# A change to a kernel

A Trainium2 kernel in Tile for eight cores. Each change is traced through the code before it is run; then its result is given, and at the end why.

## The inputs

From the reference program:

~~~python
kernel_name = 'mk_seq_postln_d2_jaxref_r8_37ae21'
~~~

The reference program's inputs, by name, type and shape, before any split over the cores:

~~~text
L0_attn_x: bfloat16 [4, 1024, 128]
L0_attn_t: bfloat16 [512, 128]
L0_ffn_w_shared_in: bfloat16 [128, 256]
L0_ffn_w_shared_out: bfloat16 [128, 128]
L0_ffn_w1_shared: bfloat16 [128, 256]
L0_ffn_w2: bfloat16 [8, 128, 128]
L0_ffn_w_gate: bfloat16 [128, 8]
L0_ffn_gate_bias: bfloat16 [8]
L1_attn_phazor: bfloat16 [128, 2]
L1_attn_phazor_init: bfloat16 [128, 2]
L1_attn_last_conv_re: bfloat16 [128]
L1_attn_last_conv_im: bfloat16 [128]
L1_ffn_w_shared_in: bfloat16 [128, 256]
L1_ffn_w_shared_out: bfloat16 [128, 128]
L1_ffn_w1_shared: bfloat16 [128, 256]
L1_ffn_w2: bfloat16 [8, 128, 128]
L1_ffn_w_gate: bfloat16 [128, 8]
L1_ffn_gate_bias: bfloat16 [8]
~~~

## The kernel

This version passes the check below. Lines that stand in the diff are not repeated here, as marked.

~~~python
import concourse.bass as bass
from concourse import mybir
from concourse.replica_groups import get_dma_mask_from_physical, logical_to_physical_core_id, PhysicalAddress
bf16 = mybir.dt.bfloat16
f16 = mybir.dt.float16
f32 = mybir.dt.float32
Alu = mybir.AluOpType
Act = mybir.ActivationFunctionType
X_AX = mybir.AxisListType.X
SH = ("core_a", "core_b", "hbm")
EPS = 1e-5
def input_shard_spec():
    return {"L0_attn_x": (None, None, SH), "L0_attn_t": (None, SH)}
def kernel(tc, ins, outs):
    from contextlib import ExitStack
    with ExitStack() as st:
        _body(tc, ins, outs, st)
def _body(tc, ins, outs, st):
    nc = tc.nc
    out = outs[0]
    V, A, Gp, PE = nc.vector, nc.scalar, nc.gpsimd, nc.tensor
    cst = st.enter_context(tc.sbuf_pool(name="cst", bufs=1))
    wk = st.enter_context(tc.sbuf_pool(name="wk", bufs=2))
    dr = st.enter_context(tc.tile_pool(name="dr", bufs=1, space=bass.MemoryType.DRAM))
    ps = st.enter_context(tc.psum_pool(name="ps", bufs=1))
    def bank(name, tag, bufs, dt=f32):
# ... lines 27 to 33 stand in the diff
    def warm(dst, n):
        for _ in range(n):
            PE.matmul(dst, ident[:], wsrc, start=True, stop=True)
    st.enter_context(
        tc.manual_schedule(
            engines={mybir.EngineType.PE, mybir.EngineType.Activation, mybir.EngineType.DVE, mybir.EngineType.Pool}
        )
    )
    x_in, t_in = ins["L0_attn_x"], ins["L0_attn_t"]
    X = cst.tile([128, 4, 8, 16], bf16, name="X")
    TT = cst.tile([128, 640, 16], bf16, name="TT")
    tpad = dr.tile([256, 16], bf16, name="tpad")
    zt = cst.tile([128, 16], bf16, name="zt")
    praw = cst.tile([128, 6], bf16, name="praw")
    V.memset(zt[:], 0.0)
    def skew_ap(base, row0, nrows):
        a = base[row0 : row0 + 1, :]
        return bass.AP(a.tensor, a.offset, [[16, 64], [1, nrows * 16]])
    def flat(t):
        return t.rearrange("p u c -> p (u c)")
    W = []
    for L in ("L0_ffn", "L1_ffn"):
        d = {}
        d["win"] = cst.tile([128, 256], bf16, name=L + "win")
        d["w1"] = cst.tile([128, 256], bf16, name=L + "w1")
# ... lines 59 to 64 stand in the diff
        q.dma_start(out=d["wg"][:], in_=ins[L + "_w_gate"][:, :])
        q.dma_start(out=d["w1"][:], in_=ins[L + "_w1_shared"][:, :])
        q.dma_start(out=d["win"][:], in_=ins[L + "_w_shared_in"][:, :])
        q.dma_start(out=d["gb"][:], in_=ins[L + "_gate_bias"][:].unsqueeze(0))
        q.dma_start(out=d["wout"][:], in_=ins[L + "_w_shared_out"][:, :])
    def load_w2(q, L, d):
        q.dma_start(out=d["w2"][:], in_=ins[L + "_w2"][:, :, :].rearrange("e h c -> h e c"))
    scr = cst.tile([128, 1], f32, name="scr")
    A.activation(out=scr[:], in_=zt[:, 0:1], func=Act.Exp)
    nc.sync.dma_start(out=X[:].rearrange("p b i c -> p (b i) c"), in_=x_in[:, :, :].rearrange("b (i j) c -> j (b i) c", j=128))
    nc.scalar.dma_start(out=praw[:, 0:2], in_=ins["L1_attn_phazor"][:, :])
    nc.scalar.dma_start(out=tpad[192:256, :], in_=t_in[0:64, :])
    nc.scalar.dma_start(out=tpad[64:192, :], in_=zt[:])
    nc.scalar.dma_start(out=tpad[0:64, :], in_=t_in[448:512, :])
    for u0, n in ((192, 128), (128, 64), (320, 128), (448, 128)):
        nc.sync.dma_start(out=flat(TT[0:64, u0 : u0 + n, :]), in_=skew_ap(t_in, u0 - 127, n))
    nc.sync.dma_start(out=flat(TT[0:64, 64:128, :]), in_=skew_ap(tpad, 129, 64))
    nc.sync.dma_start(out=flat(TT[0:64, 576:640, :]), in_=skew_ap(tpad, 1, 64))
    load_w2(nc.sync, "L0_ffn", W[0])
    load_small(nc.sync, "L0_ffn", W[0])
    nc.sync.dma_start(out=praw[:, 2:4], in_=ins["L1_attn_phazor_init"][:, :])
    nc.sync.dma_start(out=praw[:, 4:5], in_=ins["L1_attn_last_conv_re"][:].unsqueeze(1))
    nc.sync.dma_start(out=praw[:, 5:6], in_=ins["L1_attn_last_conv_im"][:].unsqueeze(1))
    flip = cst.tile([128, 128], bf16, name="flip")
    identb = cst.tile([128, 128], bf16, name="identb")
    ident = cst.tile([128, 128], f16, name="ident")
    wsrc = X[:].rearrange("p b i c -> p (b i c)")[:, 0:224]
    eps = cst.tile([128, 1], f32, name="eps")
    half = cst.tile([128, 1], f32, name="half")
    mone = cst.tile([128, 1], f32, name="mone")
    nhalf = cst.tile([128, 1], f32, name="nhalf")
    ones = cst.tile([1, 128], bf16, name="ones")
    iota = cst.tile([128, 512], f32, name="iota")
    for t, base, step in ((flip, -127, 1), (identb, 0, -1)):
        Gp.memset(t[:], 0.0)
# ... lines 100 to 105 stand in the diff
    Gp.memset(eps[:], EPS)
    Gp.memset(ones[:], 1.0)
    a2s = cst.tile([128, 8, 64], f16, name="a2s")
    a2d = cst.tile([128, 8, 4, 16], f16, name="a2d")
    Kall = cst.tile([128, 9, 2], f32, name="Kall")
    Ks = cst.tile([128, 2], f32, name="Ks")
    fin = cst.tile([128, 8, 4, 128], bf16, name="fin")
    x4 = fin[:, 0]
    cc = st.enter_context(tc.collective(replica_groups=[list(range(8))], shared_outs=[a2d[:], Kall[:, 1:9, :], fin[:, 1:8]], sems=6))
    s_a2a, s_k, *s_f = cc.sems
    Gp.tensor_copy(ident[:], identb[:])
    Gp.iota(iota[:], pattern=[[1, 512]], base=0, channel_multiplier=0, allow_small_or_imprecise_dtypes=True)
    sel = cst.tile([128, 8, 2], f32, name="sel")
    Gp.memset(sel[:], 0.0)
    Gp.memset(sel[:, 0:8:2, 0:1], 1.0)
    Gp.memset(sel[:, 1:8:2, 1:2], 1.0)
    pf = cst.tile([128, 6], f32, name="pf")
    sm = cst.tile([128, 48], f32, name="sm")
    UB = cst.tile([128, 3, 17], f32, name="UB")
    UA = cst.tile([128, 3, 33], f32, name="UA")
    rt = cst.tile([128, 512], f16, name="rt")
    r511 = cst.tile([128, 1], f32, name="r511")
    tmp = cst.tile([128, 2, 16], f32, name="tmp")
    msel = cst.tile([128, 2], f32, name="msel")
    def col(i, n=1):
        return sm[:, i : i + n]
    def stt(o, a, s, b, op0=Alu.mult, op1=Alu.add):
        return V.scalar_tensor_tensor(out=o, in0=a, scalar=s, in1=b, op0=op0, op1=op1)
    def ts(o, a, s, op=Alu.mult):
        return V.tensor_scalar(out=o, in0=a, scalar1=s, scalar2=None, op0=op)
    def table_head():
        V.tensor_copy(pf[:, 0:2], praw[:, 0:2])
        V.memset(UB[:, 0:3, 0:1], 0.0)
        V.tensor_mul(col(8, 2), pf[:, 0:2], pf[:, 0:2])
        V.memset(UA[:, 0:3, 0:1], 0.0)
        V.tensor_add(col(0), col(8), col(9))
        V.memset(UB[:, 1, 0:1], 1.0)
        V.memset(UA[:, 1, 0:1], 1.0)
        Gp.tensor_tensor(out=col(1), in0=col(0), in1=half[:], op=Alu.pow)
    def table_base1():
        ts(col(3), col(1), -1.0)
        V.reciprocal(col(2), col(1))
        A.activation(out=col(6), in_=col(1), func=Act.Exp, scale=-1.0)
        A.activation(out=rt[:], in_=iota[:], func=Act.Exp, scale=col(3))
        A.activation(out=r511[:], in_=iota[:, 511:512], func=Act.Exp, scale=col(3))
    def table_base2():
        ts(UB[:, 1:3, 1], pf[:, 0:2], col(2))
    def power_step(P, k):
        ts(tmp[:, :, 0:k], P[:, 1:3, 1 : k + 1], P[:, 1, k : k + 1])
        h = (k + 1) // 2
        ts(P[:, 0, k - h + 1 : k + 1], P[:, 2, k - h + 1 : k + 1], -1.0)
        stt(P[:, 1:3, k + 1 : 2 * k + 1], P[:, 0:2, 1 : k + 1], P[:, 2, k : k + 1], tmp[:, :, 0:k])
    tq = cst.tile([128, 2, 2, 16], f32, name="tq")
    def pool_step(k):
        b = [128, 2, k]
        h = k // 2
        Gp.tensor_mul(UA[:, 0, h + 1 : k + 1], UA[:, 2, h + 1 : k + 1], mone[:].to_broadcast([128, k - h]))
# ... lines 163 to 173 stand in the diff
            identb[:],
            X[:, :, :, c0 : c0 + n].rearrange("p b i c -> p (b i) c"),
            start=True,
            stop=False,
            skip_group_check=True,
        )
    def conv_copy(d):
        hi = 128 * d + 128 if d < 4 else 576
        V.tensor_copy(flat(TT[64:128, 128 * d : hi, :]), flat(TT[0:64, 128 * d + 64 : hi + 64, :]))
    def conv_mm(d, last=False, part=(0, 1)):
        for c0, n, pc in (pcs[q] for q in part):
            for c in range(n):
                PE.matmul(
                    pc.rearrange("p (c b i) -> p c b i", c=n, b=4)[:, c, :, d:8],
                    TT[:, 128 * d : 128 + 128 * d, c0 + c],
                    XF[:, :, 0 : 8 - d, c0 + c],
                    start=False,
                    stop=(last and c == n - 1),
                    skip_group_check=True,
                )
    V.memset(TT[0:64, 0:64, :], 0.0)
    V.memset(TT[64:128, 576:640, :], 0.0)
    pid = nc.vector.partition_id()
    V.tensor_copy(msel[:], sel[:, bass.ds(pid, 1), :].rearrange("p a b -> p (a b)"))
    xfv = XF[:].rearrange("p b i c -> p (b i c)")
    A.copy(xfv, pxf[:])
    table_head()
    conv_copy(1)
    conv_mm(1)
    table_base1()
    table_base2()
    conv_copy(2)
    conv_mm(2)
    power_step(UB, 1)
    conv_copy(3)
    conv_mm(3)
    conv_copy(0)
    conv_mm(0)
    power_step(UB, 2)
    conv_copy(4)
    conv_mm(4, True)
    power_step(UB, 4)
    power_step(UB, 8)
    V.tensor_copy(UA[:, 1:3, 1], UB[:, 1:3, 16])
    ts(UB[:, 0, 9:17], UB[:, 2, 9:17], -1.0)
    for k in (1, 2, 4):
        power_step(UA, k)
# ... lines 221 to 226 stand in the diff
    cc.wait_inc(s_a2a, inc, acquire=[a2d[:]])
    A.activation(out=scr[:], in_=eps[:], func=Act.Sqrt)
    for nm in ("w2", "wg", "w1", "win", "gb", "wout"):
        t = W[1][nm]
        Gp.memset(t[:, 0, 0:1] if nm == "w2" else t[:, 0:1], 0.0)
    load_w2(nc.sync, "L1_ffn", W[1])
    load_small(nc.sync, "L1_ffn", W[1])
    CS = cst.tile([128, 2, 512], f16, name="CS")
    PQ = cst.tile([128, 2, 512], f16, name="PQ")
    E = cst.tile([128, 2, 512], f16, name="E")
    M = cst.tile([128, 2, 2, 256], f32, name="M")
    def table_half(h):
        def v(t):
            return t.rearrange("p k (a b) -> p k a b", b=16)
        tk = slice(256 * h, 256 * h + 256)
        ar, ai = (UA[:, k, 16 * h : 16 * h + 16].unsqueeze(2).to_broadcast([128, 16, 16]) for k in (1, 2))
        ops = []
        for k in range(2):
            br, bi = (UB[:, k + q, 0:16].unsqueeze(1).to_broadcast([128, 16, 16]) for q in (1, 0))
            ops += [
                lambda k=k, br=br: Gp.tensor_mul(v(M[:, 0])[:, k], ar, br),
                lambda k=k, bi=bi: Gp.tensor_mul(v(M[:, 1])[:, k], ai, bi),
                lambda k=k: Gp.tensor_add(CS[:, k, tk], M[:, 0, k, :], M[:, 1, k, :]),
            ]
        return ops
    def table_e(k, eng):
        eng.tensor_mul(E[:, k, :], CS[:, k, :], rt[:])
    phr, phim = pf[:, 2:3], pf[:, 3:4]
    Dg = cst.tile([128, 3, 128], f16, name="Dg")
    def table_dg():
        return [lambda k=k, c=c: A.activation(out=Dg[:, k, :], in_=ident[:], func=Act.Copy, scale=c) for k, c in enumerate((phr, phim))]
    def table_pq():
        qs = []
        for k in range(2):
            q = big("pq")
            PE.matmul(q[:], Dg[:, 0, :], CS[:, k, :], start=True, stop=False)
            PE.matmul(q[:], Dg[:, 1 if k else 2, :], CS[:, 1 - k, :], start=False, stop=True)
            qs.append(q)
        return qs
    lam, ll, l512, t512, Ak, Bk = col(12, 3), col(16, 2), col(20, 3), col(24, 3), col(28, 2), col(30, 2)
    KM = cst.tile([128, 2, 2], f32, name="KM")
    KT = cst.tile([128, 2, 3], f32, name="KT")
    def neg(o, a):
        Gp.tensor_mul(o, a, mone[:].to_broadcast([128, o.shape[1]]))
    def cmul(o, p, wr, wi, t):
        ts(col(t, 2), p[:, 1:3], wr)
        stt(o, p[:, 0:2], wi, col(t, 2))
    def pcmul(o, p, wr, wi, t):
        Gp.tensor_mul(col(t, 2), p[:, 1:3], wr.to_broadcast([128, 2]))
        Gp.tensor_mul(col(t + 2, 2), p[:, 0:2], wi.to_broadcast([128, 2]))
        Gp.tensor_add(o, col(t, 2), col(t + 2, 2))
    def table_l():
        Gp.tensor_mul(lam, UB[:, 0:3, 1], col(6).to_broadcast([128, 3]))
        Gp.tensor_mul(t512, UA[:, 0:3, 32], col(6).to_broadcast([128, 3]))
    def table_s():
        pcmul(ll, lam, pf[:, 4:5], pf[:, 5:6], 32)
        Gp.tensor_mul(l512, t512, r511[:].to_broadcast([128, 3]))
        pcmul(Ak, t512, phr, phim, 36)
    def table_k():
        even, odd = msel[:, 0:1], msel[:, 1:2]
        pcmul(Bk, l512, ll[:, 0:1], ll[:, 1:2], 40)
        Gp.tensor_mul(KM[:, 0, 0:2], Ak, even.to_broadcast([128, 2]))
        neg(KM[:, 1, 0:1], KM[:, 0, 1:2])
        Gp.tensor_copy(KM[:, 1, 1:2], KM[:, 0, 0:1])
        neg(ll[:, 1:2], ll[:, 1:2])
        neg(Bk[:, 1:2], Bk[:, 1:2])
        Gp.tensor_mul(KT[:, :, 0], Bk, even.to_broadcast([128, 2]))
# ... lines 294 to 573 stand in the diff
    x2T = cst.tile([128, 512], f16, name="x2T")
# ... lines 575 to 582 stand in the diff
    Gp.tensor_mul(UA[:, 0, 9:17], UA[:, 2, 9:17], mone[:].to_broadcast([128, 8]))
    for u in table_half(0):
        u()
    pool_step(16)
# ... lines 587 to 593 stand in the diff
    def rotate(h, xt):
        tk = slice(256 * h, 256 * h + 256)
        V.tensor_tensor(out=AA[:, :, tk], in0=CS[:, :, tk], in1=xt[:, tk].unsqueeze(1).to_broadcast([128, 2, 256]), op=Alu.mult)
    def scan(h, k):
        tk = slice(256 * h, 256 * h + 256)
        V.tensor_tensor_scan(
            out=G[:, k, tk],
            data0=col(6).to_broadcast([128, 256]),
            data1=AA[:, k, tk],
            initial=(G[:, k, 255:256] if h else 0.0),
            op0=Alu.mult,
            op1=Alu.add,
        )
    def back(h):
        tk = slice(256 * h, 256 * h + 256)
        V.tensor_mul(Y[:, :, tk], G[:, :, tk], PQ[:, :, tk])
    tr2, qs = [], []
    def hook0(q):
        if q == 0:
            for u in ops[1:4]:
                u()
        elif q == 1:
            for u in ops[4:]:
                u()
            Gp.tensor_mul(Dg[:, 2, :], Dg[:, 1, :], mone[:].to_broadcast([128, 128]))
            table_l()
            table_s()
            table_k()
            table_e(0, Gp)
        elif q == 2:
            tr2.extend(tr_tile())
            tr_half(x2, 0, tr2[0])
            qs.extend(table_pq())
        elif q == 3:
            evac(x2T, 0, tr2[0], True)
        elif q == 4:
            rotate(0, x2T)
        else:
# ... lines 632 to 638 stand in the diff
        PE.transpose(pt[:, 128 * i : 128 * i + 128], x2[:, i, :], ident[:])
# ... lines 640 to 656 stand in the diff
    stt(Ks[:], KM[:, :, 1], G[:, 1, 511:512], KT[:, :, 0])
    inc = cc.remote_dma_broadcast_einops(Kall[:, 1:9, :], Ks[:], remote_sem=s_k, repeat="R p f -> S p R f")
    cc.wait_inc(s_k, inc, acquire=[Kall[:, 1:9, :]])
# ... lines 660 to 682 stand in the diff
        rank = arm.logical % 8
        chip = [phys(arm.logical - rank + q) for q in range(8)]
        masks = [get_dma_mask_from_physical(q.phys, chip[0].phys) for q in chip]
        for i in range(4):
            if rank:
                cc.remote_dma(
                    fin[:, rank, i, :],
                    x4[:, i, :],
                    remote_sem=s_f[i],
                    pid=chip[0].pnc,
                    routing_id=chip[0].rid,
                    dma_engine_mask=masks[rank],
                )
            else:
                cc.wait_inc(s_f[i], sum(bin(m).count("1") for m in masks[1:]), acquire=[fin[:, 1:8, i, :]])
                if i % 2:
                    tk = slice(i - 1, i + 1)
                    nc.sync.dma_start(out=ov[:, :, i // 2, :], in_=fin[:, :, tk, :].rearrange("p r i c -> p r (i c)"))
~~~

## The check

Each version is built for the chip and then run in the instruction-level simulator with its race detector on. The run must end, and the outputs must be finite and agree with the reference within bounds. A version can fail by a data race, a semaphore race, a deadlock, NaN or inf, wrong values, a read of memory that it has not written, or a refusal by the build. The simulator fills memory that was never written with NaN and refuses most reads of bytes that still belong to an earlier tile. Tile gives a tile its slot at its first write; tiles of one tag take their slots in the order in which the code first writes them, while other ready work may be reordered; a deadlock over slots is found when the kernel is built. The race detector takes semaphore waits and drains, with what follows from them, as order. Queue order serves between TensorE's matmuls and transposes, except in the row-tile case below; on another engine it does not order a compute instruction's write after an earlier compute instruction's read, whatever the distance. It also counts as data races, when nothing orders them, two engines on one PSUM bank and 32-partition quadrant, reads included; two matmuls from different row tiles of one tiling mode into one bank and quadrant; and two Pool instructions in which different Q7 cores both read or both write the same 16 partitions, the cores being counted from each operand's start partition. A wait on an engine's compute instruction covers its earlier compute instructions. Most reads of SBUF or PSUM bytes last written under another tensor's name are refused, padding included.

## Change 1, to the kernel above

~~~diff
--- before.py
+++ after.py
@@ -27,7 +27,7 @@
         return ps.tile([128, 512], dt, name=name, tag=tag, bufs=bufs)
     def big(name):
         return bank(name, "big", 3)
-    def acc_bank(name):
+    def afsbank(name):
         return bank(name, "acc", 4)
     def tr_bank(name, dt=f32):
         return bank(name, "tr", 1, dt)
@@ -59,6 +59,8 @@
         d["wout"] = cst.tile([128, 128], bf16, name=L + "wout")
         d["w2"] = cst.tile([128, 8, 128], bf16, name=L + "w2")
         d["wg"] = cst.tile([128, 8], bf16, name=L + "wg")
+        d["up"] = cst.tile([128, 512], f16, name=L + "up")
+        d["gate"] = cst.tile([128, 8], f16, name=L + "gate")
         d["gb"] = cst.tile([1, 8], bf16, name=L + "gb")
         W.append(d)
     def load_small(q, L, d):
@@ -100,6 +102,11 @@
         Gp.affine_select(
             out=t[:], in_=t[:], compare_op=Alu.not_equal, fill=1.0, base=base, pattern=[[step, 128]], channel_multiplier=1
         )
+    ctr = cst.tile([128, 128], bf16, name="ctr")
+    Gp.memset(ctr[:], -1.0 / 128)
+    Gp.affine_select(
+        out=ctr[:], in_=ctr[:], compare_op=Alu.not_equal, fill=127.0 / 128, base=0, pattern=[[-1, 128]], channel_multiplier=1
+    )
     Gp.memset(half[:], 0.5)
     Gp.memset(mone[:], -1.0)
     Gp.memset(nhalf[:], -0.5)
@@ -163,11 +170,300 @@
         Gp.tensor_mul(tq[:, 0, :, 0:k], UA[:, 1:3, 1 : k + 1], UA[:, 1, k : k + 1].unsqueeze(1).to_broadcast(b))
         Gp.tensor_mul(tq[:, 1, :, 0:k], UA[:, 0:2, 1 : k + 1], UA[:, 2, k : k + 1].unsqueeze(1).to_broadcast(b))
         Gp.tensor_add(UA[:, 1:3, k + 1 : 2 * k + 1], tq[:, 0, :, 0:k], tq[:, 1, :, 0:k])
+    class Stats:
+        def __init__(self, views):
+            self.views, self.n = views, len(views)
+            self.mv = wk.tile([128, 2, 2], f32, name="mv", tag="mv", bufs=6)
+            self.rs = wk.tile([128, 2], f32, name="rs", tag="rs", bufs=6)
+            self.sd = wk.tile([128, 2], f32, name="sd", tag="sd", bufs=6)
+            self.bs = {}
+        def bn(self, *ids):
+            for i in ids or range(self.n):
+                self.bs[i] = wk.tile([128, 6], f32, name="bs", tag="bs", bufs=8)
+                V.bn_stats(out=self.bs[i][:], in_=self.views[i])
+        def ag(self, *ids):
+            for i in ids or range(self.n):
+                V.bn_aggr(out=self.mv[:, i, :], in_=self.bs[i][:])
+        def pw(self):
+            n = self.n
+            Gp.tensor_add(self.sd[:, 0:n], self.mv[:, 0:n, 1], eps[:].to_broadcast([128, n]))
+            Gp.tensor_tensor(out=self.rs[:, 0:n], in0=self.sd[:, 0:n], in1=nhalf[:].to_broadcast([128, n]), op=Alu.pow)
+        def fin(self):
+            n = self.n
+            A.activation(out=self.sd[:, 0:n], in_=self.mv[:, 0:n, 1], func=Act.Sqrt, bias=eps[:])
+        def rec(self):
+            V.reciprocal(self.rs[:, 0 : self.n], self.sd[:, 0 : self.n])
+        def __getitem__(self, i):
+            if i >= self.n:
+                raise IndexError
+            return self.views[i], self.mv[:, i, 0:1], self.rs[:, i : i + 1]
+    def ln_norm(s, o, on_act=False):
+        v, m, r = s
+        if on_act:
+            nb = wk.tile([128, 1], f32, name="nb", tag="nb", bufs=5)
+            stt(nb[:], m, -1.0, r, op1=Alu.mult)
+            A.activation(out=o, in_=v, func=Act.Identity, scale=r, bias=nb[:])
+        else:
+            V.tensor_scalar(out=o, in0=v, scalar1=m, scalar2=r, op0=Alu.subtract, op1=Alu.mult)
+    def center(w):
+        p, q = big("ctr"), big("ctr")
+        for k, nm in enumerate(("w1", "win")):
+            PE.matmul(p[:, 256 * k : 256 * k + 256], ctr[:], w[nm][:], start=True, stop=True)
+        PE.matmul(q[:, 0:8], ctr[:], w["wg"][:], start=True, stop=True)
+        A.copy(w["up"][:], p[:])
+        A.copy(w["gate"][:], q[:, 0:8])
+    def tr_tile():
+        b = tr_bank("tr")
+        return b[:, 0:256].bitcast(f16), b[:, 288:512]
+    def tr_half(xn, h, pt):
+        for i in (2 * h, 2 * h + 1):
+            PE.transpose(pt[:, 128 * i : 128 * i + 128], xn[:, i, :], ident[:])
+    def evac(xT, h, pt, act=False):
+        tk = slice(256 * h, 256 * h + 256)
+        (A.copy if act else V.tensor_copy)(xT[:, tk], pt[:, tk])
+    def tiles(t):
+        return [t[:, i, :] for i in range(4)]
+    class Ffn:
+        def __init__(self, xn, xT, w):
+            self.xn, self.xT, self.w = xn, xT, w
+            self.hs, self.p, self.g = [], [], []
+            self.acc, self.zs, self.zw = [None] * 4, [[None, None] for _ in range(4)], [[None, None] for _ in range(4)]
+        def up_mm(self, p, h, c):
+            tk = slice(256 * h, 256 * h + 256)
+            for k in range(2):
+                fs = slice(256 * k + c, 256 * k + c + 128)
+                PE.matmul(p[:, 256 * k : 256 * k + 256], self.w["up"][:, fs], self.xT[:, tk], start=True, stop=True)
+        def bias(self):
+            pl = afsbank("pl")[:, 0:16].rearrange("p (i e) -> p i e", e=8)
+            PE.matmul(
+                pl, ones[:], self.w["gb"][:].unsqueeze(1).to_broadcast([1, 2, 8]), start=True, stop=False, skip_group_check=True
+            )
+            return pl
+        def up_a(self, h):
+            pa = big("pa")
+            self.up_mm(pa, h, 0)
+            self.p.append([pa])
+        def silu(self, h):
+            sg = wk.tile([128, 512], f16, name="sg", tag="sg")
+            A.activation(out=sg[:], in_=self.p[h][0][:], func=Act.Silu)
+            self.p[h][0] = sg
+        def logits(self, h, pl):
+            for i in range(2):
+                PE.matmul(
+                    pl[:, i, :],
+                    self.xT[:, 256 * h + 128 * i : 256 * h + 128 * i + 128],
+                    self.w["gate"][:],
+                    start=False,
+                    stop=True,
+                    skip_group_check=True,
+                )
+            self.p[h].append(pl)
+        def up_b(self, h):
+            pb = afsbank("pb")
+            self.up_mm(pb, h, 128)
+            self.p[h].append(pb)
+        def gate(self, h, parts=1):
+            hd = wk.tile([128, 2, 256], f16, name="hd", tag="hd")
+            sg, _, pb = self.p[h]
+            hv, n = hd[:].rearrange("p k t -> p (k t)"), 512 // parts
+            self.hs.append(hd)
+            return [
+                lambda c=c: V.tensor_tensor(out=hv[:, c : c + n], in0=pb[:, c : c + n], in1=sg[:, c : c + n], op=Alu.mult)
+                for c in range(0, 512, n)
+            ]
+        def route(self, h):
+            def g(name, n=8, dt=f32):
+                return wk.tile([128, 2, n], dt, name=name, tag=name, bufs=3)
+            m8, D, Th, dn, Ex, Mk, Wm = (g(n) for n in ("m8", "D", "Th", "dn", "Ex", "Mk", "Wm"))
+            sx, rx, wd = g("sx", 1), g("rx", 1), g("wd", 8, f16)
+            self.g.append(wd)
+            pl, b2 = self.p[h][1], [128, 2, 8]
+            first = [
+                lambda: V.max(out=m8[:, 0, :], in_=pl[:, 0, :]),
+                lambda: V.max(out=m8[:, 1, :], in_=pl[:, 1, :]),
+                lambda: V.tensor_tensor(out=D[:], in0=pl, in1=m8[:, :, 0:1].to_broadcast(b2), op=Alu.subtract),
+                lambda: V.tensor_tensor(out=Mk[:], in0=pl, in1=m8[:, :, 1:2].to_broadcast(b2), op=Alu.is_ge),
+            ]
+            def tanh():
+                A.activation(out=Th[:], in_=D[:], func=Act.Tanh, scale=0.5)
+            second = [
+                lambda: V.tensor_scalar(out=dn[:], in0=Th[:], scalar1=-1.0, scalar2=1.0, op0=Alu.mult, op1=Alu.add),
+                lambda: V.reciprocal(dn[:], dn[:]),
+                lambda: stt(Ex[:], Th[:], 1.0, dn[:], op0=Alu.add, op1=Alu.mult),
+                lambda: V.tensor_reduce(out=sx[:, :, 0], in_=Ex[:], axis=X_AX, op=Alu.add),
+                lambda: V.tensor_tensor(out=Wm[:], in0=Ex[:], in1=Mk[:], op=Alu.mult),
+                lambda: V.reciprocal(rx[:], sx[:]),
+                lambda: V.tensor_tensor(out=wd[:], in0=Wm[:], in1=rx[:].to_broadcast(b2), op=Alu.mult),
+            ]
+            return first, tanh, second
+        def down_mm(self, i, k):
+            h, j = divmod(i, 2)
+            z = big("z")
+            PE.matmul(
+                z[:], self.hs[h][:, 0, 128 * j : 128 * j + 128], self.w["w2"][:, 4 * k : 4 * k + 4, :], start=True, stop=True
+            )
+            self.zs[i][k] = z
+        def down_ev(self, i, k):
+            zs = wk.tile([128, 128, 4], bf16, name="zs", tag="zs", bufs=8)
+            A.copy(zs[:].rearrange("p c e -> p e c"), self.zs[i][k][:].rearrange("p (e c) -> p e c", e=4))
+            self.zs[i][k] = zs[:]
+        def down(self, i, k):
+            self.down_mm(i, k)
+            self.down_ev(i, k)
+        def weigh(self, i, k, eng=V):
+            zw = wk.tile([128, 128, 4], bf16, name="zw", tag="zw", bufs=8)
+            wd = self.g[i // 2][:, i % 2, 4 * k : 4 * k + 4]
+            eng.tensor_tensor(
+                out=zw[:], in0=self.zs[i][k], in1=wd.unsqueeze(1).to_broadcast([128, 128, 4]), op=Alu.mult
+            )
+            self.zw[i][k] = zw
+        def sum_head(self, i):
+            h, j = divmod(i, 2)
+            a = self.acc[i] = afsbank("acc")[:, 0:128]
+            PE.matmul(a, self.hs[h][:, 1, 128 * j : 128 * j + 128], self.w["wout"][:], start=True, stop=False)
+            PE.matmul(a, ident[:], self.xn[:, i, :], start=False, stop=False)
+        def sum_exp(self, i, ks=(0, 1)):
+            for k in ks:
+                for e in range(4):
+                    PE.matmul(self.acc[i], ident[:], self.zw[i][k][:, :, e], start=False, stop=(k == 1 and e == 3))
+    def zip_emit(a, b):
+        a, b = list(a), list(b)
+        while a or b:
+            for q in (a, b):
+                if q:
+                    q.pop(0)()
+    def ffn_mid(f, raw, xT, views, tr, norm, nwarm=0, side=()):
+        pt = tr
+        plA = f.bias()
+        dg = wk.tile([128, 4, 128], f16, name="dg", tag="dg")
+        a, b = Stats(views[0:2]), Stats(views[2:4])
+        def diag(i):
+            ts(dg[:, i, :], ident[:], (a, b)[i // 2].rs[:, i % 2 : i % 2 + 1])
+        def turn(i):
+            PE.matmul(pt[:, 128 * i : 128 * i + 128], raw[i], dg[:, i, :], start=True, stop=True)
+        a.bn()
+        a.ag()
+        a.fin()
+        b.bn()
+        a.rec()
+        b.ag()
+        b.fin()
+        A.activation(out=scr[:], in_=eps[:], func=Act.Silu)
+        diag(0)
+        diag(1)
+        turn(0)
+        turn(1)
+        if nwarm:
+            warm(big("wm")[:, 0:224], nwarm)
+        b.rec()
+        diag(2)
+        evac(xT, 0, pt)
+        diag(3)
+        f.stat = [a[0], a[1], b[0], b[1]]
+        norm(0)
+        f.up_a(0)
+        f.silu(0)
+        for u in side[:1]:
+            u()
+        turn(2)
+        turn(3)
+        f.logits(0, plA)
+        evac(xT, 1, pt)
+        f.up_b(0)
+        plB = f.bias()
+        f.up_a(1)
+        f.logits(1, plB)
+        f.up_b(1)
+        ra, ta, sa = f.route(0)
+        rb, tb, sb = f.route(1)
+        for u in ra:
+            u()
+        ta()
+        f.silu(1)
+        for u in side[1:]:
+            u()
+        ga = f.gate(0, 2)
+        ga[0]()
+        sa[0]()
+        ga[1]()
+        f.down(0, 0)
+        zip_emit(sa[1:], rb)
+        f.down(0, 1)
+        tb()
+        f.gate(1)[0]()
+        f.down(1, 0)
+        f.sum_head(0)
+        f.sum_head(1)
+        f.down(1, 1)
+        f.down(2, 0)
+        f.down_mm(2, 1)
+        return sb
+    def ffn_back(f, sb, xo, act2, norm, hook):
+        w = f.weigh
+        st4 = [None] * 4
+        def stats(i):
+            st4[i] = Stats([f.acc[i]])
+            return st4[i]
+        sb[0]()
+        w(0, 0)
+        w(0, 1)
+        hook(0)
+        f.down_mm(3, 0)
+        f.sum_exp(0)
+        f.down_mm(3, 1)
+        w(1, 0)
+        f.sum_exp(1, (0,))
+        sb[1]()
+        w(1, 1)
+        f.sum_exp(1, (1,))
+        f.sum_head(2)
+        f.sum_head(3)
+        sb[2]()
+        norm(1)
+        stats(0).bn()
+        sb[3]()
+        sb[4]()
+        st4[0].ag()
+        sb[5]()
+        st4[0].pw()
+        norm(2)
+        stats(1).bn()
+        sb[6]()
+        st4[1].ag()
+        st4[1].pw()
+        f.down_ev(2, 1)
+        f.down_ev(3, 0)
+        f.down_ev(3, 1)
+        A.activation(out=scr[:], in_=eps[:], func=Act.Sqrt)
+        w(2, 0)
+        w(2, 1)
+        f.sum_exp(2)
+        w(3, 0)
+        f.sum_exp(3, (0,))
+        ln_norm(st4[0][0], xo[0], True)
+        ln_norm(st4[1][0], xo[1], True)
+        hook(1)
+        w(3, 1)
+        f.sum_exp(3, (1,))
+        hook(2)
+        stats(2).bn()
+        st4[2].ag()
+        st4[2].fin()
+        stats(3).bn()
+        hook(3)
+        st4[2].rec()
+        st4[3].ag()
+        st4[3].fin()
+        ln_norm(st4[2][0], xo[2], act2)
+        hook(4)
+        st4[3].rec()
+        ln_norm(st4[3][0], xo[3])
+        hook(5)
     XF = cst.tile([128, 4, 8, 16], bf16, name="XF")
     pxf = tr_bank("pxf")
     PE.matmul(pxf[:], flip[:], X[:].rearrange("p b i c -> p b (i c)"), start=True, stop=True)
     CA = 10
-    pcs = [(c0, n, acc_bank("pc")[:, 0 : 32 * n]) for c0, n in ((0, CA), (CA, 16 - CA))]
+    pcs = [(c0, n, afsbank("pc")[:, 0 : 32 * n]) for c0, n in ((0, CA), (CA, 16 - CA))]
     for c0, n, pc in pcs:
         PE.matmul(
             pc.rearrange("p (c f) -> p f c", c=n),
@@ -221,6 +517,7 @@
     a2v = a2s[:].rearrange("p h (i c) -> p (h i) c", c=16)
     for c0, n, pc in pcs:
         A.copy(a2v[:, :, c0 : c0 + n], pc.rearrange("p (c f) -> p f c", c=n))
+    center(W[0])
     inc = cc.remote_dma_broadcast_einops(
         a2d[:].rearrange("p q i c -> p q (i c)"), a2s[:], remote_sem=s_a2a, rearrange="R p S f -> S p R f"
     )
@@ -294,280 +591,6 @@
         Gp.tensor_mul(KT[:, :, 1], ll, odd.to_broadcast([128, 2]))
         Gp.tensor_add(KT[:, :, 2], KT[:, :, 0], KT[:, :, 1])
         Gp.tensor_copy(Kall[:, 0, :], ll)
-    class Stats:
-        def __init__(self, views):
-            self.views, self.n = views, len(views)
-            self.mv = wk.tile([128, 2, 2], f32, name="mv", tag="mv", bufs=6)
-            self.rs = wk.tile([128, 2], f32, name="rs", tag="rs", bufs=6)
-            self.sd = wk.tile([128, 2], f32, name="sd", tag="sd", bufs=6)
-            self.bs = {}
-        def bn(self, *ids):
-            for i in ids or range(self.n):
-                self.bs[i] = wk.tile([128, 6], f32, name="bs", tag="bs", bufs=8)
-                V.bn_stats(out=self.bs[i][:], in_=self.views[i])
-        def ag(self, *ids):
-            for i in ids or range(self.n):
-                V.bn_aggr(out=self.mv[:, i, :], in_=self.bs[i][:])
-        def pw(self):
-            n = self.n
-            Gp.tensor_add(self.sd[:, 0:n], self.mv[:, 0:n, 1], eps[:].to_broadcast([128, n]))
-            Gp.tensor_tensor(out=self.rs[:, 0:n], in0=self.sd[:, 0:n], in1=nhalf[:].to_broadcast([128, n]), op=Alu.pow)
-        def fin(self):
-            n = self.n
-            A.activation(out=self.sd[:, 0:n], in_=self.mv[:, 0:n, 1], func=Act.Sqrt, bias=eps[:])
-        def rec(self):
-            V.reciprocal(self.rs[:, 0 : self.n], self.sd[:, 0 : self.n])
-        def __getitem__(self, i):
-            if i >= self.n:
-                raise IndexError
-            return self.views[i], self.mv[:, i, 0:1], self.rs[:, i : i + 1]
-    def ln_half(views, xn, mid):
-        a, b = Stats(views[0:2]), Stats(views[2:4])
-        a.bn()
-        a.ag()
-        a.fin()
-        b.bn()
-        a.rec()
-        b.ag()
-        b.fin()
-        for i in range(2):
-            ln_norm(a[i], xn[:, i, :])
-        b.rec()
-        A.activation(out=scr[:], in_=eps[:], func=Act.Silu)
-        ln_norm(b[0], xn[:, 2, :])
-        mid()
-        ln_norm(b[1], xn[:, 3, :])
-    def ln_norm(s, o, on_act=False):
-        v, m, r = s
-        if on_act:
-            nb = wk.tile([128, 1], f32, name="nb", tag="nb", bufs=5)
-            stt(nb[:], m, -1.0, r, op1=Alu.mult)
-            A.activation(out=o, in_=v, func=Act.Identity, scale=r, bias=nb[:])
-        else:
-            V.tensor_scalar(out=o, in0=v, scalar1=m, scalar2=r, op0=Alu.subtract, op1=Alu.mult)
-    def tr_tile():
-        b = tr_bank("tr")
-        return b[:, 0:256].bitcast(f16), b[:, 288:512]
-    def tr_half(xn, h, pt):
-        for i in (2 * h, 2 * h + 1):
-            PE.transpose(pt[:, 128 * i : 128 * i + 128], xn[:, i, :], ident[:])
-    def evac(xT, h, pt, act=False):
-        tk = slice(256 * h, 256 * h + 256)
-        (A.copy if act else V.tensor_copy)(xT[:, tk], pt[:, tk])
-    def tiles(t):
-        return [t[:, i, :] for i in range(4)]
-    class Ffn:
-        def __init__(self, xn, xT, w):
-            self.xn, self.xT, self.w = xn, xT, w
-            self.hs, self.p, self.g = [], [], []
-            self.acc, self.zs, self.zw = [None] * 4, [[None, None] for _ in range(4)], [[None, None] for _ in range(4)]
-        def up_mm(self, p, h, c):
-            tk = slice(256 * h, 256 * h + 256)
-            for k, nm in enumerate(("w1", "win")):
-                PE.matmul(p[:, 256 * k : 256 * k + 256], self.w[nm][:, c : c + 128], self.xT[:, tk], start=True, stop=True)
-        def bias(self):
-            pl = acc_bank("pl")[:, 0:16].rearrange("p (i e) -> p i e", e=8)
-            PE.matmul(
-                pl, ones[:], self.w["gb"][:].unsqueeze(1).to_broadcast([1, 2, 8]), start=True, stop=False, skip_group_check=True
-            )
-            return pl
-        def up_a(self, h):
-            pa = big("pa")
-            self.up_mm(pa, h, 0)
-            self.p.append([pa])
-        def silu(self, h):
-            sg = wk.tile([128, 512], f16, name="sg", tag="sg")
-            A.activation(out=sg[:], in_=self.p[h][0][:], func=Act.Silu)
-            self.p[h][0] = sg
-        def logits(self, h, pl):
-            for i in range(2):
-                PE.matmul(
-                    pl[:, i, :],
-                    self.xT[:, 256 * h + 128 * i : 256 * h + 128 * i + 128],
-                    self.w["wg"][:],
-                    start=False,
-                    stop=True,
-                    skip_group_check=True,
-                )
-            self.p[h].append(pl)
-        def up_b(self, h):
-            pb = acc_bank("pb")
-            self.up_mm(pb, h, 128)
-            self.p[h].append(pb)
-        def gate(self, h, parts=1):
-            hd = wk.tile([128, 2, 256], f16, name="hd", tag="hd")
-            sg, _, pb = self.p[h]
-            hv, n = hd[:].rearrange("p k t -> p (k t)"), 512 // parts
-            self.hs.append(hd)
-            return [
-                lambda c=c: V.tensor_tensor(out=hv[:, c : c + n], in0=pb[:, c : c + n], in1=sg[:, c : c + n], op=Alu.mult)
-                for c in range(0, 512, n)
-            ]
-        def route(self, h):
-            def g(name, n=8, dt=f32):
-                return wk.tile([128, 2, n], dt, name=name, tag=name, bufs=3)
-            m8, D, Th, dn, Ex, Mk, Wm = (g(n) for n in ("m8", "D", "Th", "dn", "Ex", "Mk", "Wm"))
-            sx, rx, wd = g("sx", 1), g("rx", 1), g("wd", 8, f16)
-            self.g.append(wd)
-            pl, b2 = self.p[h][1], [128, 2, 8]
-            first = [
-                lambda: V.max(out=m8[:, 0, :], in_=pl[:, 0, :]),
-                lambda: V.max(out=m8[:, 1, :], in_=pl[:, 1, :]),
-                lambda: V.tensor_tensor(out=D[:], in0=pl, in1=m8[:, :, 0:1].to_broadcast(b2), op=Alu.subtract),
-                lambda: V.tensor_tensor(out=Mk[:], in0=pl, in1=m8[:, :, 1:2].to_broadcast(b2), op=Alu.is_ge),
-            ]
-            def tanh():
-                A.activation(out=Th[:], in_=D[:], func=Act.Tanh, scale=0.5)
-            second = [
-                lambda: V.tensor_scalar(out=dn[:], in0=Th[:], scalar1=-1.0, scalar2=1.0, op0=Alu.mult, op1=Alu.add),
-                lambda: V.reciprocal(dn[:], dn[:]),
-                lambda: stt(Ex[:], Th[:], 1.0, dn[:], op0=Alu.add, op1=Alu.mult),
-                lambda: V.tensor_reduce(out=sx[:, :, 0], in_=Ex[:], axis=X_AX, op=Alu.add),
-                lambda: V.tensor_tensor(out=Wm[:], in0=Ex[:], in1=Mk[:], op=Alu.mult),
-                lambda: V.reciprocal(rx[:], sx[:]),
-                lambda: V.tensor_tensor(out=wd[:], in0=Wm[:], in1=rx[:].to_broadcast(b2), op=Alu.mult),
-            ]
-            return first, tanh, second
-        def down_mm(self, i, k):
-            h, j = divmod(i, 2)
-            z = big("z")
-            PE.matmul(
-                z[:], self.hs[h][:, 0, 128 * j : 128 * j + 128], self.w["w2"][:, 4 * k : 4 * k + 4, :], start=True, stop=True
-            )
-            self.zs[i][k] = z
-        def down_ev(self, i, k):
-            zs = wk.tile([128, 128, 4], bf16, name="zs", tag="zs", bufs=8)
-            A.copy(zs[:].rearrange("p c e -> p e c"), self.zs[i][k][:].rearrange("p (e c) -> p e c", e=4))
-            self.zs[i][k] = zs[:]
-        def down(self, i, k):
-            self.down_mm(i, k)
-            self.down_ev(i, k)
-        def weigh(self, i, k, eng=V):
-            zw = wk.tile([128, 128, 4], bf16, name="zw", tag="zw", bufs=8)
-            wd = self.g[i // 2][:, i % 2, 4 * k : 4 * k + 4]
-            eng.tensor_tensor(
-                out=zw[:], in0=self.zs[i][k], in1=wd.unsqueeze(1).to_broadcast([128, 128, 4]), op=Alu.mult
-            )
-            self.zw[i][k] = zw
-        def sum_head(self, i):
-            h, j = divmod(i, 2)
-            a = self.acc[i] = acc_bank("acc")[:, 0:128]
-            PE.matmul(a, self.hs[h][:, 1, 128 * j : 128 * j + 128], self.w["wout"][:], start=True, stop=False)
-            PE.matmul(a, ident[:], self.xn[:, i, :], start=False, stop=False)
-        def sum_exp(self, i, ks=(0, 1)):
-            for k in ks:
-                for e in range(4):
-                    PE.matmul(self.acc[i], ident[:], self.zw[i][k][:, :, e], start=False, stop=(k == 1 and e == 3))
-    def zip_emit(a, b):
-        a, b = list(a), list(b)
-        while a or b:
-            for q in (a, b):
-                if q:
-                    q.pop(0)()
-    def ffn_mid(f, xn, xT, views, tr, nwarm=0, side=()):
-        pt, wr = tr
-        plA = f.bias()
-        def half0():
-            tr_half(xn, 0, pt)
-            if nwarm:
-                warm(big("wm")[:, 0:224], nwarm)
-            evac(xT, 0, pt)
-        ln_half(views, xn, half0)
-        f.up_a(0)
-        f.silu(0)
-        for u in side[:1]:
-            u()
-        tr_half(xn, 1, pt)
-        f.logits(0, plA)
-        evac(xT, 1, pt)
-        f.up_b(0)
-        plB = f.bias()
-        f.up_a(1)
-        f.logits(1, plB)
-        f.up_b(1)
-        ra, ta, sa = f.route(0)
-        rb, tb, sb = f.route(1)
-        for u in ra:
-            u()
-        ta()
-        f.silu(1)
-        for u in side[1:]:
-            u()
-        ga = f.gate(0, 2)
-        ga[0]()
-        sa[0]()
-        ga[1]()
-        f.down(0, 0)
-        zip_emit(sa[1:], rb)
-        f.down(0, 1)
-        tb()
-        f.gate(1)[0]()
-        f.down(1, 0)
-        f.sum_head(0)
-        f.sum_head(1)
-        f.down(1, 1)
-        f.down(2, 0)
-        f.down_mm(2, 1)
-        return sb
-    def ffn_back(f, sb, xo, act2, hook):
-        w = f.weigh
-        st4 = [None] * 4
-        def stats(i):
-            st4[i] = Stats([f.acc[i]])
-            return st4[i]
-        sb[0]()
-        w(0, 0)
-        w(0, 1)
-        hook(0)
-        f.down_mm(3, 0)
-        f.sum_exp(0)
-        f.down_mm(3, 1)
-        w(1, 0)
-        f.sum_exp(1, (0,))
-        sb[1]()
-        w(1, 1)
-        f.sum_exp(1, (1,))
-        f.sum_head(2)
-        f.sum_head(3)
-        sb[2]()
-        stats(0).bn()
-        sb[3]()
-        sb[4]()
-        st4[0].ag()
-        sb[5]()
-        st4[0].pw()
-        stats(1).bn()
-        sb[6]()
-        st4[1].ag()
-        st4[1].pw()
-        f.down_ev(2, 1)
-        f.down_ev(3, 0)
-        f.down_ev(3, 1)
-        A.activation(out=scr[:], in_=eps[:], func=Act.Sqrt)
-        w(2, 0)
-        w(2, 1)
-        f.sum_exp(2)
-        w(3, 0)
-        f.sum_exp(3, (0,))
-        ln_norm(st4[0][0], xo[0], True)
-        ln_norm(st4[1][0], xo[1], True)
-        hook(1)
-        w(3, 1)
-        f.sum_exp(3, (1,))
-        hook(2)
-        stats(2).bn()
-        st4[2].ag()
-        st4[2].fin()
-        stats(3).bn()
-        hook(3)
-        st4[2].rec()
-        st4[3].ag()
-        st4[3].fin()
-        ln_norm(st4[2][0], xo[2], act2)
-        hook(4)
-        st4[3].rec()
-        ln_norm(st4[3][0], xo[3])
-        hook(5)
     x1 = cst.tile([128, 4, 128], f16, name="x1")
     x1T = cst.tile([128, 512], f16, name="x1T")
     x2 = cst.tile([128, 4, 128], f16, name="x2")
@@ -575,8 +598,8 @@
     def q3(t):
         return t.rearrange("p (q c) -> p q c", c=16)
     a2v = [a2d[:, :, i, :] for i in range(4)]
-    tr = tr_tile()
-    warm(tr[1], 17)
+    tr = tr_bank("turn")
+    warm(tr[:, 0:224], 17)
     f = Ffn(x1, x1T, W[0])
     pool_step(8)
     Gp.tensor_copy(pf[:, 2:6], praw[:, 2:6])
@@ -587,7 +610,14 @@
     Gp.tensor_mul(UA[:, 0, 17:33], UA[:, 2, 17:33], mone[:].to_broadcast([128, 16]))
     ops = table_half(1)
     ops[0]()
-    sb = ffn_mid(f, x1, x1T, a2v, tr, 2, table_dg())
+    def norm0(q):
+        for i in ((0, 1), (2,), (3,))[q]:
+            ln_norm(f.stat[i], x1[:, i, :])
+    raw0 = cst.tile([128, 4, 128], f16, name="raw0")
+    for h in range(2):
+        tk = slice(2 * h, 2 * h + 2)
+        A.copy(raw0[:, tk, :].rearrange("p i (q c) -> p i q c", c=16), a2d[:, :, tk, :].rearrange("p q i c -> p i q c"))
+    sb = ffn_mid(f, tiles(raw0), x1T, a2v, tr, norm0, 2, table_dg())
     AA = cst.tile([128, 2, 512], f16, name="AA")
     G = cst.tile([128, 2, 512], f16, name="G")
     Y = cst.tile([128, 2, 512], f16, name="Y")
@@ -632,7 +662,7 @@
             for k, t in enumerate(qs):
                 A.copy(PQ[:, k, :], t[:])
             scan(0, 0)
-    ffn_back(f, sb, tiles(x2), True, hook0)
+    ffn_back(f, sb, tiles(x2), True, norm0, hook0)
     pt, wr = tr2
     warm(wr, 2)
     for i in (2, 3):
@@ -640,17 +670,18 @@
     rotate(1, pt)
     evac(x2T, 1, pt, True)
     scan(0, 1)
-    acc3 = [acc_bank("l1acc")[:, 0:128] for i in range(4)]
+    acc3 = [afsbank("l1acc")[:, 0:128] for i in range(4)]
     def tv(t, i):
         h, j = divmod(i, 2)
         return t[:, 256 * h + j : 256 * h + 256 : 2]
-    def acc_y(h):
+    def afsy(h):
         for i in (2 * h, 2 * h + 1):
             for k in range(2):
                 PE.matmul(acc3[i], tv(Y[:, k, :], i), ident[:], start=False, stop=False)
     for i, a in enumerate(acc3):
         PE.matmul(a, tv(x2T, i), ident[:], start=True, stop=False)
-    warm(wr, 13)
+    center(W[1])
+    warm(wr, 10)
     scan(1, 0)
     scan(1, 1)
     stt(KT[:, :, 0], KM[:, :, 0], G[:, 0, 511:512], KT[:, :, 2])
@@ -660,23 +691,29 @@
     back(0)
     back(1)
     table_e(1, V)
-    acc_y(0)
-    acc_y(1)
-    warm(wr, 2)
+    afsy(0)
+    afsy(1)
     dK = cst.tile([128, 2, 128], f16, name="dK")
     for k in range(2):
         ts(dK[:, k, :], ident[:], Kall[:, bass.ds(pid, 1), k])
     x3 = cst.tile([128, 4, 128], f16, name="x3")
+    raw = cst.tile([128, 4, 128], f16, name="raw")
     x3T = cst.tile([128, 512], f16, name="x3T")
-    tr = tr_tile()
+    tr = tr_bank("turn")
     for i, a in enumerate(acc3):
         for k in range(2):
             PE.matmul(a, tv(E[:, k, :], i), dK[:, k, :], start=False, stop=(k == 1))
-    warm(tr[1], 12)
+        A.copy(raw[:, i, :], a)
+    warm(tr[:, 0:224], 12)
     f = Ffn(x3, x3T, W[1])
-    sb = ffn_mid(f, x3, x3T, acc3, tr, 4)
+    def norm1(q):
+        if q == 0:
+            for i in range(4):
+                _, m, rs = f.stat[i]
+                Gp.tensor_scalar(out=x3[:, i, :], in0=raw[:, i, :], scalar1=m, scalar2=rs, op0=Alu.subtract, op1=Alu.mult)
+    sb = ffn_mid(f, tiles(raw), x3T, acc3, tr, norm1, 4)
     ov = out[:, :, :].rearrange("b s c -> (b s c)").rearrange("(r h p f) -> p r h f", r=8, h=2, p=128)
-    ffn_back(f, sb, tiles(x4), False, lambda q: None)
+    ffn_back(f, sb, tiles(x4), False, norm1, lambda q: None)
     def phys(k):
         return PhysicalAddress.from_phys(logical_to_physical_core_id(k))
     for arm in tc.SwitchCoreId([mybir.EngineType.Pool, mybir.EngineType.SP], n=128):
~~~

### Trace

1. Inventory, in diff order.
 - `acc_bank` becomes `afsbank` and `acc_y` becomes `afsy`; tag "acc", 4 bufs unchanged.
 - Each layer gains `up` [128,512] f16 and `gate` [128,8] f16.
 - `ctr` [128,128] bf16 is built on Pool.
 - The classes move up. `ln_half` goes; `center`, `diag`, `turn` and a `norm` callback arrive. `up_mm` and `logits` read `up` and `gate`.
 - `dg` (tag "dg", 2 bufs) is new in `ffn_mid`.
 - `center(W[0])` follows the a2s copies; `center(W[1])` follows the first acc3 matmuls.
 - `tr` becomes a whole f32 bank of tag "tr".
 - `raw0`, `raw` (f16) are filled by ScalarE; `norm0` and `norm1` write x1 and x3.

2. Renames. `pcs`, `acc3`, `bias`, `up_b` and `sum_head` all call `afsbank`, and both calls of the old `acc_y` are now `afsy`. PSUM still counts 3 + 4 + 1 = 8 banks, which is all the Trainium skill gives per partition.

3. `ctr`. The memset gives -1/128, and the select fills 127/128 where p - j = 0. Both are exact in bf16. The matrix is symmetric, so `PE.matmul(p[...], ctr[:], w[nm][:])` yields the column-centred weights. `up` columns 0:256 hold w1 and 256:512 hold win; `up_mm` takes `256 * k + c`, c = 0 or 128, which matches. `gate` takes q[:,0:8]. The w1, win and wg loads of layer 0 stand before `center(W[0])`, those of layer 1 before `center(W[1])`. Both operands are bf16, and outputs go to PSUM and leave by ScalarE, so the operands are legal.

4. Does `center` starve tag "big"? It takes two of three slots, and each is freed by an `A.copy` that waits only for its matmul. Before `center(W[1])`, the two "pq" tiles are emptied by the `A.copy(PQ[...])` of hook0, and the z tiles by `down_ev`. No cycle.

5. The turned product. `turn(i)` computes raw[i].T @ dg[:, i, :], that is out[c,t] = raw[t,c]·rs[t], so for i = 0 and 3 it fills columns 0:128 and 384:512 of a 512-column f32 bank. `evac` reads 256h to 256h+256. With centred weights the mean drops out: W'ᵀ(x·rs) equals Wᵀ((x-m)·rs). The algebra is right. `turn(2)` writes the bank that `evac(xT, 0, pt)` reads, but it is emitted after that evacuation and Tile orders same-bank pairs of two engines.

6. Could the "acc" tag deadlock in layer 1? `plA = f.bias()` is first on PE while acc3 holds four banks. acc3[0] frees after `A.copy(raw[:, i, :], a)` and its `bn_stats`. Neither needs a PE instruction behind the bias, and `turn` reads raw rather than acc3. The queue advances. Tag "tr" has one slot: pxf, turn, tr2, turn, each last read before the next first write.

7. Layer 0 `raw0`. Both sides of the copy are [128,2,8,16] and the read follows `cc.wait_inc(s_a2a, inc, acquire=[a2d[:]])`. `raw0` is wholly written for h = 0 and 1 before `turn`. The four-dimensional view is ordinary.

8. `f.stat` is set before `norm(0)`, and `f` in `norm0` still names the layer 0 object when it is called. Stats tiles: a, b and four of `st4` make 6, against 6 bufs.

9. Who writes x1 before its readers? The old `ln_half` wrote all four xn tiles inside `ffn_mid`. Now `for i in ((0, 1), (2,), (3,))[q]:` spreads them: q = 0 writes x1[:,0:2], q = 1 writes x1[:,2], q = 2 writes x1[:,3]. The transposes no longer read x1. The remaining reader is `sum_head`: `PE.matmul(a, ident[:], self.xn[:, i, :], start=False, stop=False)` with `self.xn` = x1.
 - i = 0 and 1: called in `ffn_mid`, after `norm(0)`. Written.
 - i = 2 and 3: called in `ffn_back`, in this order: `f.sum_head(2)`, `f.sum_head(3)`, `sb[2]()`, `norm(1)`, `stats(0).bn()`, ..., `norm(2)`.
 So x1[:,2,:] is read before `norm(1)` writes it, and x1[:,3,:] well before `norm(2)`.

10. Could Tile turn this round? It takes dependencies in the order the code issues accesses. At `sum_head(2)` there is no earlier write of x1[:,2,:], so the later `norm(1)` becomes a write after that read and is held behind it. The order is fixed the wrong way on every schedule, and it is ordered, so no data race. Does another line fill those bytes? x1 is a `cst` tile; the diff prints its declaration and the lines around, and no memset or copy into it appears. `hook0` writes x2-side tiles and tables, not x1. x1 already has its slot from `norm0(0)`, so columns 256:512 of it are simply never written when PE reads them.

11. What the read yields: the simulator's NaN fill enters PSUM bank acc[2] through the identity matmul, so all of tile 2 would be NaN if the run went on. The read itself is of memory not yet written.

12. Layer 1. `norm1(0)` writes all four x3 tiles on Pool before any `sum_head`; `Gp.tensor_scalar` reads raw, mv and rs, all SBUF, so Pool touches no PSUM. Calls with q = 1 and 2 do nothing. That layer is sound, which also shows the layer 0 split to be the odd one.

13. Space. New bytes per partition: up 2048, gate 32, ctr 256, dg 2048, raw0 and raw 2048, about 6.3 KiB. The total cannot be formed from the printed tiles; the large ones, such as TT at 20 KiB, leave no sign of pressure.

14. Weighing. The only fault found is certain on every schedule: `sum_head(2)` and `sum_head(3)` of layer 0 read x1 tiles 2 and 3 before `norm(1)` and `norm(2)` write them. The forecast is a refusal or failure for a read of unwritten memory, with NaN as its consequence and the second-best label.

Verdict before the run: it reads memory that it has not written, or goes out of bounds (chance of passing: 4 in 100).

### Result

The version read memory that it had not written, or went out of bounds.

~~~text
concourse.bass_interp.WorkerFailure: Worker process crashed during simulation: 1 (exit code 1), 2 (exit code 1), 3 (exit code 1), 4 (exit code 1), 5 (exit code 1), 6 (exit code 1), 7 (exit code 1), 8 (exit code 1)
Worker 1 raised RuntimeError: Attempt to read data for sbuf tensor x1_367 (id: 60) accessed memory that's uninitialized
(The other workers' errors are in this exception's `raised`, and on stderr.)
~~~

## Trying a fix

Step 9 found this fault. The message names `x1_367`, the layer 0 tile `x1`, of which `sum_head(2)` and `sum_head(3)` read x1[:,2,:] and x1[:,3,:] before `norm(1)` and `norm(2)` write them. Worker 1's error is shown; the other seven crashed, their texts left out. Both writes must come first.

~~~diff
--- before.py
+++ after.py
@@ -417,8 +417,9 @@
         w(1, 1)
         f.sum_exp(1, (1,))
+        norm(1)
+        norm(2)
         f.sum_head(2)
         f.sum_head(3)
         sb[2]()
-        norm(1)
         stats(0).bn()
         sb[3]()
@@ -427,5 +428,4 @@
         sb[5]()
         st4[0].pw()
-        norm(2)
         stats(1).bn()
         sb[6]()
~~~

Both VectorE writes now precede the identity matmuls that read them, so each read waits for its data. They need only `a2d` and the statistics of `b`, finished in `ffn_mid`, so no new wait can close a cycle. No tile is added. In layer 1 the moved calls do nothing. The remaining risk is a second fault in the centred weights, the turned product or the layer 1 `raw` path, which the crash hid; the recount shows none. Chance of passing: 84 in 100.

The patched version passed the check.

The run confirms that with `norm(1)` and `norm(2)` ahead of `sum_head(2)` nothing unwritten is read and that layer 1, which the crash hid, passes; the patched version was not run on a chip. The patch cures the fault. It gives up the place of both norms behind `sb[2]()` and `sb[5]()`. Writing all four tiles in `norm(0)` is another place to mend, but would give up the split.

## Why change 1 failed

The deciding rule is the check's refusal to read unwritten memory. The call order that breaks it comes from the code, and Tile keeps a write that the code issues after a read behind that read.

The removed `ln_half` wrote all four tiles inside `ffn_mid`, which protected the same `sum_head` calls in the kernel before the change.

A chip would be harmed, by the code's own order: leftover SBUF bytes would replace the residual of tiles 2 and 3 (not run).

The trace in hindsight. Step 9 decided it, by setting the `sum_head` calls beside the three parts of `norm0`, and step 10 closed off the hope that scheduling could reverse the order. Recounted: 3 + 4 + 1 = 8 banks; six Stats objects against 6 bufs; 2048 + 32 + 256 + 2048 + 2048 = 6432 bytes, about 6.3 KiB; `TT` 20 KiB. One statement is false, in step 13: the total can be formed from the printed tiles, since every passage that the kernel marks as standing in the diff is printed there. Step 11's NaN spread was conditional and was not run, since the read itself stopped the workers. The first failure does not settle the doubts on the centred weights, the turned product and the layer 1 `raw` path; the patched version, which keeps those lines and passes, supports their closing. Step 10's search for another writer of x1 can be made over the whole code, since all of it is printed, and it holds.

To carry over. When a change splits one producer of a tile into several calls placed at different points, list every reader of each slice and check that the call which writes that slice is issued before it, including readers in functions whose own lines did not change.
